# A change to a kernel

A Trainium2 kernel in raw Bass. Each change is traced through the code before it is run; then its result is given, and at the end why.

## The inputs

The reference program's inputs, by name, type and shape:

~~~text
L0_attn_x: float32 [32, 512, 256]
L0_attn_Wq: float32 [256, 256]
L0_attn_bq: float32 [256]
L0_attn_Wk: float32 [256, 256]
L0_attn_bk: float32 [256]
L0_attn_Wv: float32 [256, 256]
L0_attn_bv: float32 [256]
L0_attn_Wo: float32 [256, 256]
L0_attn_bo: float32 [256]
L0_ffn_ln_gamma: float32 [256]
L0_ffn_ln_beta: float32 [256]
L0_ffn_fc1_q: int32 [256, 1024]
L0_ffn_fc1_scales: float32 [2, 1024]
L0_ffn_fc1_bias: float32 [1024]
L0_ffn_fc2_q: int32 [1024, 256]
L0_ffn_fc2_scales: float32 [8, 256]
L0_ffn_fc2_bias: float32 [256]
~~~

## The kernel

This version passes the check below. Parts that the changes do not touch are left out, as marked.

~~~python
from contextlib import ExitStack
import concourse.bass as bass
from concourse import mybir
import numpy as np
F32 = mybir.dt.float32
F32R = mybir.dt.float32r
I32 = mybir.dt.int32
ALU = mybir.AluOpType
ACT = mybir.ActivationFunctionType
P = 128
EPS = 1e-5
class Event:
    def __init__(self, sem, per, step=1, early=0):
        self.sem, self.per, self.step, self.early = sem, per, step, early
    def done(self, instruction):
        return instruction.then_inc(self.sem, self.step)
    def value(self, batch, k):
        return (batch + self.early) * (self.per * self.step) + (k + 1) * self.step
class Waiter:
# ... lines 20 to 24 left out
    def need(self, event, shift=0, k=None):
        k = event.per - 1 if k is None else k
        if self.known.get((id(event), shift), -1) >= k:
            return
        self.known[(id(event), shift)] = k
        value = event.value(self.i + shift, k)
        if not isinstance(value, int) or value > 0:
            self.engine.wait_ge(event.sem, value)
def build(nc, x, wq_t, bq, wk_t, bk, wv_t, bv, wo_t, bo, gamma, beta, q1, sc1, b1, q2, sc2, b2, out):
    B, S, D = x.shape
    F = q1.shape[1]
    HEADS = 16
    HD = D // HEADS
    C = S // P
    T = D // P
    HT = HEADS // T
# ... lines 41 to 46 stand in the diff
    out_v = out.rearrange("b (c p) d -> b p c d", p=P)
    with ExitStack() as ctx:
        def sb(name, shape, dtype=F32):
            return ctx.enter_context(nc.sbuf_tensor(name, shape, dtype))
        def bank(name):
            return ctx.enter_context(nc.psum_tensor(name, [P, 512], F32))
        def sem(name):
            return ctx.enter_context(nc.semaphore(name))
        w_hi = {n: sb(f"w{n}_hi", [P, T, D], F32R) for n in "qkvo"}
        w_lo = {n: sb(f"w{n}_lo", [P, T, D], F32R) for n in "qkvo"}
        w1_hi, w1_lo = sb("w1_hi", [P, T, F], F32R), sb("w1_lo", [P, T, F], F32R)
# ... lines 58 to 66 stand in the diff
        bias_qkm = sb("bias_qkm", [P, 2, T])
        bias_qk1 = sb("bias_qk1", [P, 2, T])
        bias_1 = sb("bias_1", [P, FT])
        bias_1in = sb("bias_1in", [P, FT])
        gamma_c, beta_c, bv_c = sb("gamma_c", [P, T]), sb("beta_c", [P, T]), sb("bv_c", [P, T])
        bias_o = sb("bias_o", [P, D])
        bias_2 = sb("bias_2", [P, D])
        x_in = sb("x_in", [P, C, D])
        xb = sb("xb", [P, C, D])
        x_hat = sb("x_hat", [P, C, D])
        xt_hi, xt_lo = sb("xt_hi", [P, T, S], F32R), sb("xt_lo", [P, T, S], F32R)
# ... lines 78 to 91 stand in the diff
        s_hi, s_lo = sb("s_hi", [P, FT, S], F32R), sb("s_lo", [P, FT, S], F32R)
        stats1, stats2 = sb("stats1", [P, C, 6]), sb("stats2", [P, C, 6])
        mv1, mv2 = sb("mv1", [P, C, 2]), sb("mv2", [P, C, 2])
# ... lines 95 to 114 stand in the diff
        def ev(name, per, **more):
            return Event(sem(name), per, **more)
        load = ev("load", 1, step=16)
        ln1_st = ev("ln1_st", 1)
        ln1_mv = ev("ln1_mv", 1)
        ln1_ve = ev("ln1_ve", 1)
        ln1_r = ev("ln1_r", 1)
        xhat = ev("xhat", 1)
        e_xb = ev("e_xb", 1)
        xt_pe, xt_h, xt_l = ev("xt_pe", T), ev("xt_h", T), ev("xt_l", T)
        qk_pe, qk_exp, qk_clip, phi = ev("qk_pe", 2 * T), ev("qk_exp", 2 * T), ev("qk_clip", 2 * T), ev("phi", 2 * T)
# ... lines 126 to 143 stand in the diff
        store = ev("store", 1, step=16, **F_)
        Waiter.idle = sem("idle")
        p_const, p_dma, p_wdma = sem("p_const"), sem("p_dma"), [sem(f"p_wdma{n}") for n in range(3)]
        p_split_a, p_split_v, p_v, p_pe, p_a = sem("p_split_a"), sem("p_split_v"), sem("p_v"), sem("p_pe"), sem("p_a")
        LAST_READ = {
            "k0": (phi, 0), "q0": (phi, 1), "k1": (phi, 2), "q1": (phi, 3), "v0": (v_sb, 1), "v1": (v_sb, 3),
            "ht0": (ht_l, 0), "ht1": (ht_l, 1), "kt0": (kt_sb, 0), "kt1": (kt_sb, 1), "den0": (den_sb, 0),
            "den1": (den_sb, 1), "z0": (e_out, 0), "z1": (e_out, 1), "wo0": (e_x1, 0), "wo1": (e_x1, 1),
            "xt0": (xt_l, 0), "xt1": (xt_l, 1),
        } | {f"f{j}": (silu, j) for j in range(FT)}
        def batch_shift(use):
            return -1 if use in FFN_USES else 1 if use in ("xt0", "xt1") else 0
        def free_bank(w, use, present):
            n = USES.index(use)
            m = n - 1
            while True:
                earlier = m < 0
                other = USES[m % len(USES)]
                shift = batch_shift(other) - earlier
                exists = other in present or (earlier and not (isinstance(w.i, int) and w.i + shift >= B))
                if USES.index(other) % 3 == USES.index(use) % 3 and exists:
# ... lines 165 to 175 left out
        def pe_projection(e, w, n, m, use, present):
            free_bank(w, use, present)
            cols = slice(m * P, (m + 1) * P)
            last = pe_split3(e, ring_bank(use)[:, :], [
                ((w_hi[n][:, t, cols], w_lo[n][:, t, cols]), (xt_hi[:, t, :], xt_lo[:, t, :])) for t in range(T)])
            qk_pe.done(last)
        def pe_tokens(e, w, n, lhs, use, present, event):
            free_bank(w, use, present)
            for h in range(2):
                toks = slice((2 * int(use[-1]) + h) * P, (2 * int(use[-1]) + h + 1) * P)
                last = pe_split3(e, ring_bank(use)[:, h * D:(h + 1) * D], [
                    ((lhs[0][:, t, toks], lhs[1][:, t, toks]), (w_hi[n][:, t, :], w_lo[n][:, t, :])) for t in range(T)])
            event.done(last)
        def pe_transposes(e, w, src, t, use, present, event):
            free_bank(w, use, present)
            for c in range(C):
                last = e.transpose(ring_bank(use)[:, c * P:(c + 1) * P], src[:, c, t * P:(t + 1) * P], ident[:, :])
            event.done(last)
        def pe_iteration(e, i, A, Fn, N):
            w = Waiter(e, i)
            present = {u for u in USES if (Fn if u in FFN_USES else N if u in ("xt0", "xt1") else A)}
            def x_transposes():
                w.need(xhat, 1)
                for t in range(T):
                    pe_transposes(e, w, x_hat, t, f"xt{t}", present, xt_pe)
            def ffn_in():
                w.need(e_hn2, -1)
                for t in range(T):
                    pe_transposes(e, w, hn2, t, f"ht{t}", present, ht_pe)
            def fc1(j):
                if not Fn:
                    return
                w.need(ht_l, -1)
                free_bank(w, f"f{j}", present)
                cols = slice(j * P, (j + 1) * P)
                f_pe.done(pe_split3(e, ring_bank(f"f{j}")[:, :], [
                    ((w1_hi[:, t, cols], w1_lo[:, t, cols]), (gt_hi[:, t, :], gt_lo[:, t, :])) for t in range(T)]))
            def fc2(n):
                if not Fn:
                    return
                w.need(sh, -1)
                w.need(sl, -1)
                free_bank(w, f"z{n}", present)
                for h in range(2):
                    toks = slice((2 * n + h) * P, (2 * n + h + 1) * P)
                    last = pe_split3(e, ring_bank(f"z{n}")[:, h * D:(h + 1) * D], [
                        ((s_hi[:, j, toks], s_lo[:, j, toks]), (w2_hi[:, j, :], w2_lo[:, j, :])) for j in range(FT)])
                z_pe.done(last)
            def k_transposes(n):
                w.need(phi, 0, 2)
                free_bank(w, f"kt{n}", present)
                for h in range(2):
                    for t in range(T):
                        c = 2 * n + h
                        last = e.transpose(ring_bank(f"kt{n}")[:, (h * T + t) * P:(h * T + t + 1) * P],
                                           phi_k[:, t, c * P:(c + 1) * P], ident[:, :])
# ... lines 232 to 244 stand in the diff
                    w.need(snap, 0, c - 1)
                    e.matmul(num[t][:, c * P:(c + 1) * P], state[:, (c - 1) % 2, t, :], phi_q[:, t, c * P:(c + 1) * P],
                             start=False, stop=False, skip_group_check=True)
            def update_state(c):
                w.need(kt_sb, 0, c // 2)
                w.need(v_sb, 0, c)
                if c:
                    w.need(snap, 0, c - 1)
                else:
                    w.need(snap, -1)
                for t in range(T):
                    last = e.matmul(state_acc[:, t * P:(t + 1) * P], k_tok[:, c, t * P:(t + 1) * P],
                                    v_pad[:, c, t * HT // 2:(t + 1) * HT // 2, 0:4:3, :],
                                    start=(c == 0 and t == 0), stop=True, skip_group_check=True)
                upd_pe.done(last)
            def values(u):
# ... lines 261 to 265 left out
                for odd in range(2):
                    for pair in range(HT // 2):
                        last = e.matmul(
                            num[t][32 * pair:32 * pair + 32, c * P:(c + 1) * P],
                            v_pad[:, c, t * HT // 2 + pair, 2 * odd:2 * odd + 2, :],
                            probs[u % 2][:, 2 * pair + odd, :],
                            start=(c == 0 and odd == 0), stop=(odd == 1), skip_group_check=True)
                av_pe.done(last)
            def denominator(t):
                w.need(qkcum, 0, t)
                free_bank(w, f"den{t}", present)
                den_pe.done(e.matmul(ring_bank(f"den{t}")[:, :], head_ones[:, :], qk[:, t, :], start=True, stop=True))
            if A:
                w.need(xt_l)
# ... lines 280 to 289 stand in the diff
                k_transposes(0)
                k_transposes(1)
            fc1(2)
            if A:
                update_state(0)
                scores(0)
                denominator(0)
            fc1(3)
            if A:
                scores(1)
                values(0)
                denominator(1)
            for u in range(2, U):
                if u < 6:
                    fc1(u + 2)
                if A:
                    if u % T == 0 and u // T < C - 1:
                        update_state(u // T)
# ... lines 308 to 313 stand in the diff
            fc2(0)
            if A:
# ... lines 316 to 323 stand in the diff
            for c in range(C):
                last = e.bn_stats(stats1[:, c, :], x_in[:, c, :])
            ln1_st.done(last)
            w.alone(ln1_st, s)
            for c in range(C):
                last = e.bn_aggr(mv1[:, c, :], stats1[:, c, :])
            ln1_mv.done(last)
            w.need(ln1_mv, s)
            ln1_ve.done(e.tensor_scalar(ve1[:, :], mv1[:, :, 1], EPS, None, ALU.add))
        def ve_x_hat(e, w, s):
            w.need(ln1_r, s)
            w.need(xt_pe, s - 1)
            for c in range(C):
                last = e.tensor_scalar(x_hat[:, c, :], x_in[:, c, :], mv1[:, c, 0:1], rstd1[:, c:c + 1],
                                       ALU.subtract, ALU.mult)
            xhat.done(last)
        def ve_lo(e, w, bank_, hi, lo, t, hi_event, shift, event):
            w.need(hi_event, shift, t)
            event.done(e.tensor_tensor(lo[:, t, :], bank_, hi[:, t, :].bitcast(F32), ALU.subtract))
        def ve_iteration(e, i, A, Fn, N):
            w = Waiter(e, i)
            def features(n):
# ... lines 346 to 348 left out
                    w.need(av_pe, -1)
                else:
                    w.need(sc_pe, -1)
                    w.need(upd_pe, -1)
                dst = phi_q if is_q else phi_k
                phi.done(e.scalar_tensor_tensor(
                    out=dst[:, m, :], in0=ring_bank("kq"[is_q] + str(m))[:, :], scalar=bias_qk1[:, 1 - is_q, m:m + 1],
                    in1=clip[:, n % 2, :], op0=ALU.add, op1=ALU.max))
            def cumulate(t):
                w.need(phi, 0, 2 * t)
# ... lines 359 to 364 stand in the diff
                w.need(sh, -1, j)
                w.need(z_pe, -2)
                sl.done(e.tensor_tensor(s_lo[:, j, :], silu_f[:, j % 2, :], s_hi[:, j, :].bitcast(F32), ALU.subtract))
            def mask(u):
                w.need(sc_pe, 0, u)
                if u >= 2:
# ... lines 371 to 381 stand in the diff
                    w.need(av_pe, 0, T * c - 1)
# ... lines 383 to 389 stand in the diff
                rden.done(e.reciprocal(part, part))
            def final(n):
                w.need(z_pe, -1, n)
                w.need(e_res, -1)
                cs = slice(2 * n, 2 * n + 2)
                e_out.done(e.scalar_tensor_tensor(
                    out=res[:, cs, :], in0=ring_bank(f"z{n}")[:, :].rearrange("p (c d) -> p c d", c=2), scalar=0.5,
                    in1=res[:, cs, :], op0=ALU.mult, op1=ALU.add))
            if A:
                for n in range(4):
                    features(n)
# ... lines 401 to 414 stand in the diff
                snapshot(0)
                mask(0)
            ffn_lo(2)
            if A:
                mask(1)
                reciprocals(0, 0)
            if N:
                ve_norm_x(e, w, 1)
            ffn_lo(3)
            for u in range(2, U):
                if A:
                    mask(u)
                    if u % T == 1 and u // T < C - 1:
                        snapshot(u // T)
                    reciprocals(*divmod(u - 1, C))
                if u < 6:
# ... lines 431 to 436 stand in the diff
                w.need(rden)
                for t in range(T):
                    attn.done(e.tensor_tensor(qk[:, t, :], num[t][:, :], qk[:, t, :], ALU.mult))
                for t in range(T):
                    ve_lo(e, w, qk[:, t, :], gt_hi, gt_lo, t, at_h, 0, at_l)
            if Fn:
                final(0)
            if A:
                w.need(e_xb)
                w.need(e_res, -1)
                for n in range(2):
                    w.need(wo_pe, 0, n)
                    cs = slice(2 * n, 2 * n + 2)
                    e_x1.done(e.tensor_tensor(x1[:, cs, :], ring_bank(f"wo{n}")[:, :].rearrange("p (c d) -> p c d", c=2),
                                              xb[:, cs, :], ALU.add))
                w.need(e_x1)
                for c in range(C):
                    last = e.bn_stats(stats2[:, c, :], x1[:, c, :])
                ln2_v.done(last)
                w.alone(ln2_v, 0, 0)
                for c in range(C):
                    last = e.bn_aggr(mv2[:, c, :], stats2[:, c, :])
                ln2_v.done(last)
                w.need(ln2_v, 0, 1)
                ln2_v.done(e.tensor_scalar(tiny[:, 0, :], mv2[:, :, 1], EPS, None, ALU.add))
                w.need(ln2_p, 0, 0)
                ln2_v.done(e.tensor_tensor(tiny[:, 2, :], tiny[:, 1, :], tiny[:, 1, :], ALU.mult))
                w.need(ln2_v, 0, 3)
# ... lines 465 to 484 stand in the diff
            w = Waiter(e, i)
            def transposed_hi(use, t, pe_event, hi, shift, event):
                w.need(pe_event, shift, t)
                event.done(e.activation(hi[:, t, :], ring_bank(use)[:, :], ACT.Copy))
            def ffn(j):
                if not Fn:
                    return
                w.need(f_pe, -1, j)
                if j >= 2:
                    w.need(sl, -1, j - 2)
                else:
                    w.need(sl, -2)
                silu.done(e.activation(silu_f[:, j % 2, :], ring_bank(f"f{j}")[:, :], ACT.Silu, bias=bias_1[:, j:j + 1]))
# ... lines 498 to 503 stand in the diff
                    w.need(qk_pe, 0, n)
                    if n >= 2:
                        w.need(phi, 0, n - 2)
                    else:
                        w.need(phi, -1)
                    part = clip[:, n % 2, :]
                    qk_clip.done(e.activation(part, ring_bank("kq"[is_q] + str(m))[:, :], ACT.Relu,
# ... lines 511 to 516 stand in the diff
                        w.need(av_pe, -1)
                    h = c % 2
                    v_sb.done(e.activation(
# ... lines 520 to 536 stand in the diff
                    w.need(kt_pe, 0, n)
                    w.need(upd_pe, -1)
                    kt_sb.done(e.activation(k_tok[:, 2 * n:2 * n + 2, :],
                                            ring_bank(f"kt{n}")[:, :].rearrange("p (c d) -> p c d", c=2), ACT.Copy))
            ffn(2)
            if A:
                w.need(den_pe, 0, 0)
                den_sb.done(e.activation(qk[:, 0, :], ring_bank("den0")[:, :], ACT.Copy))
            ffn(3)
            if A:
                w.need(den_pe, 0, 1)
# ... lines 548 to 562 stand in the diff
            ln1_r.done(e.tensor_tensor(rstd1[:, :], ve1[:, :], minus_half[:, :], ALU.pow))
        def po_xb(e, w, s):
            w.need(load, s)
            w.need(e_x1, s - 1)
            e_xb.done(e.tensor_tensor(xb[:, :, :], x_in[:, :, :], bias_o[:, None, :].to_broadcast([P, C, D]), ALU.add))
        def po_iteration(e, i, A, Fn, N):
            w = Waiter(e, i)
            if A:
                for t in range(T):
# ... lines 572 to 577 stand in the diff
                w.need(ln2_v, 0, 2)
                ln2_p.done(e.tensor_tensor(tiny[:, 1, :], tiny[:, 0, :], minus_half[:, :], ALU.pow))
                w.need(ln2_v, 0, 5)
# ... lines 581 to 592 stand in the diff
            load.done(e.dma_start(x_in[:, :, :], x_v[batch]))
        def sp_iteration(e, i, A, Fn, N, N2):
            w = Waiter(e, i)
            if N2:
                sp_load(e, w, 2, i + 2)
            if Fn:
                w.need(e_out, -1)
                store.done(e.dma_start(out_v[i - 1], res[:, :, :]))
        def run(e, iteration, **kinds):
            iteration(e, 0, True, False, True)
# ... lines 603 to 606 left out
        def early(e, *events):
            for v in events:
                e.sem_inc(v.sem, v.per * v.step)
        block = ctx.enter_context(nc.Block())
        WORDER = "kqvo"
        def stage_of(n):
            return stage_qkvo[n][:, 0:T, 0:D]
        @block.sync
        def _(e):
            e.dma_start(x_in[:, :, :], x_v[0]).then_inc(load.sem, 16)
            src = {"q": wq_t, "k": wk_t, "v": wv_t, "o": wo_t}
# ... lines 618 to 629 stand in the diff
            sp_iteration(e, 0, True, False, True, True)
            with e.Fori(1, B - 2) as i:
                sp_iteration(e, i, True, True, True, True)
            sp_iteration(e, B - 2, True, True, True, False)
            sp_iteration(e, B - 1, True, True, False, False)
            sp_iteration(e, B, False, True, False, False)
            e.wait_ge(store.sem, store.value(B - 1, 0))
        @block.scalar
        def _(e):
            with nc.allow_non_contiguous_dma("small bias vectors, a feature per partition"):
                for dst, src in ((bias_qk[:, 0, :], bq), (bias_qk[:, 1, :], bk), (gamma_c[:, :], gamma),
                                 (beta_c[:, :], beta), (bv_c[:, :], bv), (bias_1in[:, :], b1)):
                    e.dma_start(dst, src.rearrange("(t p) -> p t", p=P)).then_inc(p_dma, 16)
            e.dma_start(bias_o[:, :], bo.rearrange("(a d) -> a d", a=1).to_broadcast([P, D])).then_inc(p_dma, 16)
            e.dma_start(bias_2[:, :], b2.rearrange("(a d) -> a d", a=1).to_broadcast([P, D])).then_inc(p_dma, 16)
            e.wait_ge(p_wdma[0], 16 * len(WORDER))
            for n in WORDER:
                e.activation(w_hi[n][:, :, :], stage_of(n), ACT.Copy).then_inc(p_split_a, 1)
            for t in range(T):
                transposed = ring_bank(f"xt{t}")
# ... lines 650 to 663 stand in the diff
            e.wait_ge(p_const, 6)
            n = 6
            def select(ap, compare, base, pattern, mult, fill):
                nonlocal n
                e.affine_select(out=ap, in_=ap, compare_op=compare, fill=fill, base=base, pattern=pattern,
                                channel_multiplier=mult).then_inc(p_const, 1)
                n += 1
                e.wait_ge(p_const, n)
            select(ident[:, :], ALU.not_equal, 0, [[-1, P]], 1, 1.0)
# ... lines 673 to 693 stand in the diff
            e.tensor_scalar(bias_qk1[:, :, :], bias_qk[:, :, :], 1.0, None, ALU.add).then_inc(p_v, 1)
            e.tensor_scalar(bias_qkm[:, :, :], bias_qk[:, :, :], -1.0, None, ALU.mult).then_inc(p_v, 1)
            e.tensor_scalar(bias_2[:, :], bias_2[:, :], 0.5, None, ALU.mult).then_inc(p_v, 1)
            w = Waiter(e, -1)
            ve_norm_x(e, w, 1)
            ve_x_hat(e, w, 1)
            for k, n in enumerate(WORDER):
                e.wait_ge(p_split_a, k + 1)
                e.tensor_tensor(w_lo[n][:, :, :], stage_of(n), w_hi[n][:, :, :].bitcast(F32), ALU.subtract)\
# ... lines 703 to 733 stand in the diff
            e.wait_ge(p_const, 7)
            w = Waiter(e, -1)
            w.need(xhat, 1)
            for t in range(T):
                for c in range(C):
                    last = e.transpose(ring_bank(f"xt{t}")[:, c * P:(c + 1) * P], x_hat[:, c, t * P:(t + 1) * P],
                                       ident[:, :])
                xt_pe.done(last)
            e.wait_ge(p_split_v, 5)
# ... lines 743 to 753 stand in the diff
            e.wait_ge(p_v, 9)
            e.wait_ge(p_const, CONSTS)
            early(e, ht_pe, f_pe, z_pe)
            run(e, pe_iteration)
_INS = ["x", "wq_t", "bq", "wk_t", "bk", "wv_t", "bv", "wo_t", "bo", "gamma", "beta", "q1", "sc1", "b1", "q2", "sc2", "b2"]
def kernel(L0_attn_x, L0_attn_Wq, L0_attn_bq, L0_attn_Wk, L0_attn_bk, L0_attn_Wv, L0_attn_bv, L0_attn_Wo, L0_attn_bo,
           L0_ffn_ln_gamma, L0_ffn_ln_beta, L0_ffn_fc1_q, L0_ffn_fc1_scales, L0_ffn_fc1_bias,
           L0_ffn_fc2_q, L0_ffn_fc2_scales, L0_ffn_fc2_bias):
    import concourse.bacc as bacc
# ... lines 763 to 778 left out
~~~

## The check

Each version is built for the chip and then run in the instruction-level simulator with its race detector on. The run must end, and the outputs must be finite and agree with the reference within bounds. A version can fail by a data race, a semaphore race, a deadlock, NaN or inf, wrong values, a read of memory that it has not written, or a refusal by the build. The simulator fills memory that was never written with NaN and refuses most reads of bytes that still belong to an earlier tile.

## Change 1, to the kernel above

~~~diff
--- before.py
+++ after.py
@@ -41,6 +41,7 @@
     FT = F // P
     HALF = P // 2
     U = C * T
+    HV = HT // 2
     G1, G2 = sc1.shape[0], sc2.shape[0]
     assert D == 2 * P and S == 4 * P and HD == 16 and G1 == T and G2 == FT
     x_v = x.rearrange("b (c p) d -> b p c d", p=P)
@@ -58,9 +59,9 @@
         w2_hi, w2_lo = sb("w2_hi", [P, FT, D], F32R), sb("w2_lo", [P, FT, D], F32R)
         ident = sb("ident", [P, P])
         head_ones = sb("head_ones", [P, P])
-        state_mask = sb("state_mask", [P, T, P])
-        causal = sb("causal", [P, 2, HALF])
-        head_col = sb("head_col", [P, HT])
+        causal = sb("causal", [P, P])
+        head_col = sb("head_col", [P, HV])
+        head_one = sb("head_one", [P, HT])
         ones = sb("ones", [P, 1])
         minus_half = sb("minus_half", [P, C])
         bias_qk = sb("bias_qk", [P, 2, T])
@@ -78,14 +79,14 @@
         clip = sb("clip", [P, 2, S])
         phi_q, phi_k = sb("phi_q", [P, T, S]), sb("phi_k", [P, T, S])
         qk = sb("qk", [P, T, S])
-        q_heads = sb("q_heads", [P, T, HT, S])
+        qh_hi, qh_lo = sb("qh_hi", [P, T, HV, S], F32R), sb("qh_lo", [P, T, HV, S], F32R)
+        k_hi, k_lo = sb("k_hi", [P, T, S], F32R), sb("k_lo", [P, T, S], F32R)
         k_tok = sb("k_tok", [P, C, D])
         v_pad = sb("v_pad", [P, C, HT * T // 2, 4, HD])
         probs = [sb(f"probs{n}", [P, HT, P]) for n in range(2)]
         state = sb("state", [P, 2, T, P])
         gt_hi, gt_lo = sb("gt_hi", [P, T, S], F32R), sb("gt_lo", [P, T, S], F32R)
         x1 = sb("x1", [P, C, D])
-        hn = sb("hn", [P, C, D])
         hn2 = sb("hn2", [P, C, D])
         res = sb("res", [P, C, D])
         silu_f = sb("silu_f", [P, 2, S])
@@ -95,20 +96,21 @@
         ve1, rstd1 = sb("ve1", [P, C]), sb("rstd1", [P, C])
         tiny = sb("tiny", [P, 6, C])
         stage_qkvo = {n: t for n, t in zip("qkvo", (phi_q, phi_k, k_tok, x1))}
-        stage = q_heads[:, :, :, :].rearrange("p t h s -> p (t h s)")
-        N1, N2 = T * F, FT * D
-        q1_i = stage[:, 0:N1].bitcast(I32).rearrange("p (g n) -> p g n", g=T)
-        sc1_b = stage[:, N1:2 * N1].rearrange("p (g n) -> p g n", g=T)
-        q2_i = stage[:, 2 * N1:2 * N1 + N2].bitcast(I32).rearrange("p (g n) -> p g n", g=FT)
-        sc2_b = stage[:, 2 * N1 + N2:2 * (N1 + N2)].rearrange("p (g n) -> p g n", g=FT)
-        w1_f = stage[:, 0:N1].rearrange("p (g n) -> p g n", g=T)
-        w2_f = stage[:, 2 * N1:2 * N1 + N2].rearrange("p (g n) -> p g n", g=FT)
+        def flat(tile_):
+            return tile_[:].rearrange("p a n -> p (a n)")
+        def groups(ap, n):
+            return ap.rearrange("p (g n) -> p g n", n=n)
+        v_flat = v_pad[:, :, :, :, :].rearrange("p c r a x -> p (c r a x)")
+        w1_f = [v_flat[:, t * F:(t + 1) * F] for t in range(T)]
+        w1_raw = [flat(probs[0]), flat(hn2)]
+        w2_f = [groups(flat(qk), D), groups(flat(res), D)]
+        sc2_b = [groups(flat(clip), D), groups(flat(silu_f), D)]
         num = [bank(f"num{t}") for t in range(T)]
         state_acc = bank("state_acc")
-        sc_a, sc_b = bank("sc_a"), bank("sc_b")
+        sc = [bank(f"sc{r}") for r in range(2)]
         ring = [bank(f"ring{n}") for n in range(3)]
-        USES = (["k0", "q0", "k1", "q1", "v0", "v1", "ht0", "ht1", "f0", "f1", "kt0", "kt1", "f2",
-                 "den0", "f3", "den1", "f4", "f5", "f6", "f7", "z0", "wo0", "wo1", "xt0", "xt1", "z1"])
+        USES = ["k0", "q0", "k1", "q1", "ht0", "ht1", "v0", "v1", "f0", "f1", "kt0", "kt1", "f2",
+                "den0", "f3", "den1", "f4", "f5", "f6", "f7", "xt0", "xt1", "z0", "wo0", "wo1", "z1"]
         FFN_USES = {"ht0", "ht1", "z0", "z1"} | {f"f{j}" for j in range(FT)}
         def ring_bank(use):
             return ring[USES.index(use) % 3]
@@ -126,18 +128,18 @@
         v_pe, v_sb = ev("v_pe", C // 2), ev("v_sb", C)
         kt_pe, kt_sb = ev("kt_pe", C // 2), ev("kt_sb", C // 2)
         kcum, qkcum = ev("kcum", T), ev("qkcum", T)
-        qh0, qh1 = ev("qh0", 1), ev("qh1", 1)
+        e_kh, e_kl, e_qh, e_ql = ev("e_kh", T), ev("e_kl", T), ev("e_qh", T), ev("e_ql", T)
         sc_pe, masked = ev("sc_pe", U), ev("masked", 2 * U)
         upd_pe, snap = ev("upd_pe", C - 1), ev("snap", C - 1)
         av_pe = ev("av_pe", U)
         den_pe, den_sb, rden = ev("den_pe", T), ev("den_sb", T), ev("rden", U)
         attn, at_h, at_l = ev("attn", T), ev("at_h", T), ev("at_l", T)
         wo_pe, e_x1 = ev("wo_pe", C // 2), ev("e_x1", C // 2)
-        ln2_v = ev("ln2_v", 6)
+        ln2_v = ev("ln2_v", 7)
         ln2_p = ev("ln2_p", 2)
-        e_hn, e_hn2 = ev("e_hn", 1), ev("e_hn2", 1)
-        res_a, e_res = ev("res_a", 1), ev("e_res", 1)
+        e_hn2 = ev("e_hn2", 1)
         F_ = dict(early=1)
+        e_hn, res_a, e_res = ev("e_hn", 1, **F_), ev("res_a", 1, **F_), ev("e_res", 1, **F_)
         ht_pe, ht_h, ht_l = ev("ht_pe", T, **F_), ev("ht_h", T, **F_), ev("ht_l", T, **F_)
         f_pe, silu, sh, sl = ev("f_pe", FT, **F_), ev("silu", FT, **F_), ev("sh", FT, **F_), ev("sl", FT, **F_)
         z_pe, e_out = ev("z_pe", C // 2, **F_), ev("e_out", C // 2, **F_)
@@ -232,13 +234,16 @@
                 kt_pe.done(last)
             def scores(u):
                 c, t = divmod(u, T)
-                w.need((qh0, qh1)[t])
+                w.need(e_kl, 0, t)
+                w.need(e_ql, 0, t)
                 w.need(masked, *((0, 2 * u - 1) if u else (-1, 2 * U - 1)))
-                lo, hi = slice(c * P, c * P + HALF), slice(c * P + HALF, (c + 1) * P)
-                k_lo, k_hi = phi_k[:, t, lo], phi_k[:, t, hi]
-                e.matmul(sc_a[0:HALF, :], k_lo, q_heads[:, t, :, lo], start=True, stop=True)
-                e.matmul(sc_b[HALF:P, :], k_hi, q_heads[:, t, :, hi], start=True, stop=True)
-                sc_pe.done(e.matmul(sc_b[0:HALF, :], k_lo, q_heads[:, t, :, hi], start=True, stop=True))
+                toks = slice(c * P, (c + 1) * P)
+                for n, (ks, qs) in enumerate(((k_hi, qh_hi), (k_hi, qh_lo), (k_lo, qh_hi))):
+                    for r in range(2):
+                        half = slice(r * HALF, (r + 1) * HALF)
+                        last = e.matmul(sc[r][:, :], ks[half, t, toks], qs[half, t, :, toks],
+                                        start=(n == 0), stop=(n == 2))
+                sc_pe.done(last)
             def from_state(u):
                 c, t = divmod(u, T)
                 if c:
@@ -280,10 +285,11 @@
                 for m in range(T):
                     pe_projection(e, w, "k", m, f"k{m}", present)
                     pe_projection(e, w, "q", m, f"q{m}", present)
+            if Fn:
+                ffn_in()
+            if A:
                 for n in range(2):
                     pe_tokens(e, w, "v", (xt_hi, xt_lo), f"v{n}", present, v_pe)
-            if Fn:
-                ffn_in()
             fc1(0)
             fc1(1)
             if A:
@@ -308,6 +314,8 @@
                     scores(u)
                     from_state(u - 1)
                     values(u - 1)
+                if N and u == 6:
+                    x_transposes()
             if A:
                 from_state(U - 1)
                 values(U - 1)
@@ -316,8 +324,6 @@
                 w.need(at_l)
                 for n in range(2):
                     pe_tokens(e, w, "o", (gt_hi, gt_lo), f"wo{n}", present, wo_pe)
-            if N:
-                x_transposes()
             fc2(1)
         def ve_norm_x(e, w, s):
             w.need(load, s)
@@ -359,6 +365,16 @@
                 w.need(attn, -1)
                 kcum.done(e.tensor_tensor_scan(qk[:, t, :], ones[:, 0:1].to_broadcast([P, S]), phi_k[:, t, :], 0.0,
                                                ALU.mult, ALU.add))
+            def split_lo(t):
+                w.need(sc_pe, -1)
+                w.need(e_kh, 0, t)
+                e_kl.done(e.tensor_tensor(k_lo[:, t, :], phi_k[:, t, :], k_hi[:, t, :].bitcast(F32), ALU.subtract))
+                w.need(e_qh, 0, t)
+                for v in range(HV):
+                    last = e.scalar_tensor_tensor(
+                        out=qh_lo[:, t, v, :], in0=phi_q[:, t, :], scalar=head_col[:, v:v + 1],
+                        in1=qh_hi[:, t, v, :].bitcast(F32), op0=ALU.mult, op1=ALU.subtract)
+                e_ql.done(last)
             def ffn_lo(j):
                 if not Fn:
                     return
@@ -371,11 +387,10 @@
                     w.need(av_pe, 0, u - 2)
                 else:
                     w.need(av_pe, -1)
-                pr = probs[u % 2]
-                for bank_, rows, qs, m in ((sc_a, HALF, slice(0, HALF), 0), (sc_b, P, slice(HALF, P), 1)):
+                for r in range(2):
                     masked.done(e.tensor_tensor(
-                        pr[0:rows, :, qs], bank_[0:rows, :].rearrange("p (h q) -> p h q", h=HT),
-                        causal[0:rows, m, None, :].to_broadcast([rows, HT, HALF]), ALU.mult))
+                        probs[u % 2][:, r * HV:(r + 1) * HV, :], sc[r][:, :].rearrange("p (h q) -> p h q", h=HV),
+                        causal[:, None, :].to_broadcast([P, HV, P]), ALU.mult))
             def snapshot(c):
                 w.need(upd_pe, 0, c)
                 if c >= 2:
@@ -383,7 +398,7 @@
                 else:
                     w.need(av_pe, -1)
                 snap.done(e.tensor_tensor(state[:, c % 2, :, :], state_acc[:, 0:T * P].rearrange("p (t f) -> p t f", t=T),
-                                          state_mask[:, :, :], ALU.mult))
+                                          head_ones[:, None, :].to_broadcast([P, T, P]), ALU.mult))
             def reciprocals(t, n):
                 w.need(den_sb, 0, t)
                 part = qk[:, t, n * P:(n + 1) * P]
@@ -401,14 +416,16 @@
             if Fn:
                 for t in range(T):
                     ve_lo(e, w, ring_bank(f"ht{t}")[:, :], gt_hi, gt_lo, t, ht_h, -1, ht_l)
-            if A:
-                w.need(phi, 0, 1)
-                w.need(sc_pe, -1)
-                for h in range(HT):
-                    last = e.tensor_scalar(q_heads[:, 0, h, :], phi_q[:, 0, :], head_col[:, h:h + 1], None, ALU.mult)
-                qh0.done(last)
+                w.need(store, -2)
+                for c in range(C):
+                    last = e.tensor_scalar(res[:, c, :], x1[:, c, :], mv2[:, c, 0:1], tiny[:, 1, c:c + 1],
+                                           ALU.subtract, ALU.mult)
+                e_hn.done(last)
+            if A:
                 cumulate(0)
+                split_lo(0)
                 cumulate(1)
+                split_lo(1)
             ffn_lo(0)
             ffn_lo(1)
             if A:
@@ -431,6 +448,9 @@
                     ffn_lo(u + 2)
                 if N and u == 3:
                     ve_x_hat(e, w, 1)
+            if N:
+                for t in range(T):
+                    ve_lo(e, w, ring_bank(f"xt{t}")[:, :], xt_hi, xt_lo, t, xt_h, 1, xt_l)
             if A:
                 reciprocals(T - 1, C - 1)
                 w.need(av_pe)
@@ -465,20 +485,14 @@
                 ln2_v.done(e.tensor_tensor(tiny[:, 2, :], tiny[:, 2, :], mv2[:, :, 1], ALU.mult))
                 w.need(ln2_v, 0, 4)
                 ln2_v.done(e.tensor_scalar(tiny[:, 3, :], tiny[:, 2, :], EPS, None, ALU.add))
-                w.need(e_res, -1)
-                for c in range(C):
-                    last = e.tensor_scalar(hn[:, c, :], x1[:, c, :], mv2[:, c, 0:1], tiny[:, 1, c:c + 1],
-                                           ALU.subtract, ALU.mult)
-                e_hn.done(last)
-                w.need(e_hn)
                 w.need(ln2_p, 0, 1)
+                ln2_v.done(e.tensor_tensor(tiny[:, 5, :], tiny[:, 4, :], tiny[:, 1, :], ALU.mult))
+                w.need(ln2_v)
                 w.need(ht_pe, -1)
                 for c in range(C):
-                    last = e.tensor_scalar(hn2[:, c, :], hn[:, c, :], tiny[:, 4, c:c + 1], None, ALU.mult)
+                    last = e.tensor_scalar(hn2[:, c, :], x1[:, c, :], mv2[:, c, 0:1], tiny[:, 5, c:c + 1],
+                                           ALU.subtract, ALU.mult)
                 e_hn2.done(last)
-            if N:
-                for t in range(T):
-                    ve_lo(e, w, ring_bank(f"xt{t}")[:, :], xt_hi, xt_lo, t, xt_h, 1, xt_l)
             if Fn:
                 final(1)
         def ac_iteration(e, i, A, Fn, N):
@@ -498,6 +512,13 @@
                 w.need(silu, -1, j)
                 w.need(z_pe, -2)
                 sh.done(e.activation(s_hi[:, j, :], silu_f[:, j % 2, :], ACT.Copy))
+            def split_hi(t):
+                w.need(sc_pe, -1)
+                w.need(phi, 0, 2 * t + 1)
+                e_kh.done(e.activation(k_hi[:, t, :], phi_k[:, t, :], ACT.Copy))
+                for v in range(HV):
+                    last = e.activation(qh_hi[:, t, v, :], phi_q[:, t, :], ACT.Copy, scale=head_col[:, v:v + 1])
+                e_qh.done(last)
             if A:
                 for n in range(4):
                     m, is_q = n // 2, n % 2
@@ -511,6 +532,12 @@
                                               bias=bias_qkm[:, 1 - is_q, m:m + 1], scale=-1.0))
                     w.need(qk_clip, 0, n)
                     qk_exp.done(e.activation(part, part, ACT.Exp, scale=-1.0))
+            if Fn:
+                for t in range(T):
+                    w.need(wo_pe, -1)
+                    transposed_hi(f"ht{t}", t, ht_pe, gt_hi, -1, ht_h)
+            if A:
+                split_hi(0)
                 for c in range(C):
                     w.need(v_pe, 0, c // 2)
                     if c == 0:
@@ -520,17 +547,9 @@
                         v_pad[:, c, :, 0:4:3, :],
                         ring_bank(f"v{c // 2}")[:, h * D:(h + 1) * D].rearrange("p (r a x) -> p r a x", a=2, x=HD),
                         ACT.Copy))
-            if Fn:
-                for t in range(T):
-                    w.need(wo_pe, -1)
-                    transposed_hi(f"ht{t}", t, ht_pe, gt_hi, -1, ht_h)
-            if A:
-                w.need(phi, 0, 3)
-                w.need(sc_pe, -1)
-                for h in range(HT):
-                    last = e.activation(q_heads[:, 1, h, :], phi_q[:, 1, :], ACT.Copy, scale=head_col[:, h:h + 1])
-                qh1.done(last)
             ffn(0)
+            if A:
+                split_hi(1)
             ffn(1)
             if A:
                 for n in range(2):
@@ -548,15 +567,15 @@
                 den_sb.done(e.activation(qk[:, 1, :], ring_bank("den1")[:, :], ACT.Copy))
             for j in range(4, FT):
                 ffn(j)
+            if N:
+                for t in range(T):
+                    w.need(v_pe, 0)
+                    transposed_hi(f"xt{t}", t, xt_pe, xt_hi, 1, xt_h)
             if A:
                 for t in range(T):
                     w.need(attn, 0, t)
                     w.need(f_pe, -1)
                     at_h.done(e.activation(gt_hi[:, t, :], qk[:, t, :], ACT.Copy))
-            if N:
-                for t in range(T):
-                    w.need(v_pe, 0)
-                    transposed_hi(f"xt{t}", t, xt_pe, xt_hi, 1, xt_h)
         def po_norm(e, w, s):
             w.need(ln1_ve, s)
             w.need(xhat, s - 1)
@@ -572,6 +591,11 @@
                     w.need(kcum, 0, t)
                     w.need(phi, 0, 2 * t + 1)
                     qkcum.done(e.tensor_tensor(qk[:, t, :], qk[:, t, :], phi_q[:, t, :], ALU.mult))
+            if Fn:
+                w.need(e_hn, -1)
+                res_a.done(e.tensor_tensor(res[:, :, :], x1[:, :, :], res[:, :, :], ALU.add))
+                w.need(res_a, -1)
+                e_res.done(e.tensor_tensor(res[:, :, :], res[:, :, :], bias_2[:, None, :].to_broadcast([P, C, D]), ALU.add))
             if N:
                 po_norm(e, w, 1)
             if A:
@@ -581,12 +605,6 @@
                 ln2_p.done(e.tensor_tensor(tiny[:, 4, :], tiny[:, 3, :], minus_half[:, :], ALU.pow))
             if N:
                 po_xb(e, w, 1)
-            if A:
-                w.need(e_hn)
-                w.need(store, -1)
-                res_a.done(e.tensor_tensor(res[:, :, :], x1[:, :, :], hn[:, :, :], ALU.add))
-                w.need(res_a)
-                e_res.done(e.tensor_tensor(res[:, :, :], res[:, :, :], bias_2[:, None, :].to_broadcast([P, C, D]), ALU.add))
         def sp_load(e, w, s, batch):
             w.need(xhat, s - 1)
             w.need(e_xb, s - 1)
@@ -618,12 +636,15 @@
             for n in WORDER:
                 e.dma_start(stage_qkvo[n][:, 0:T, 0:D] if n in "qk" else stage_qkvo[n][:, 0:T, :],
                             src[n].rearrange("(t p) n -> p t n", p=P)).then_inc(p_wdma[0], 16)
-            e.dma_start(q1_i, q1.rearrange("(t p) n -> p t n", p=P)).then_inc(p_wdma[1], 16)
-            for g in range(G1):
-                e.dma_start(sc1_b[:, g, :], sc1[g:g + 1, :].to_broadcast([P, F])).then_inc(p_wdma[1], 16)
-            e.dma_start(q2_i, q2.rearrange("(t p) n -> p t n", p=P)).then_inc(p_wdma[2], 16)
-            for g in range(G2):
-                e.dma_start(sc2_b[:, g, :], sc2[g:g + 1, :].to_broadcast([P, D])).then_inc(p_wdma[2], 16)
+            for t in range(T):
+                e.dma_start(w1_f[t].bitcast(I32), q1[t * P:(t + 1) * P, :]).then_inc(p_wdma[1], 16)
+                e.dma_start(w1_raw[t], sc1[t:t + 1, :].to_broadcast([P, F])).then_inc(p_wdma[1], 16)
+            for n in range(2):
+                e.dma_start(w2_f[n].bitcast(I32), q2[n * F // 2:(n + 1) * F // 2, :].rearrange("(g p) n -> p g n", p=P))\
+                    .then_inc(p_wdma[2], 16)
+                for g in range(FT // 2):
+                    e.dma_start(sc2_b[n][:, g, :], sc2[n * FT // 2 + g:n * FT // 2 + g + 1, :].to_broadcast([P, D]))\
+                        .then_inc(p_wdma[2], 16)
             early(e, store)
             w = Waiter(e, -1)
             sp_load(e, w, 2, 1)
@@ -650,14 +671,16 @@
                 e.wait_ge(xt_pe.sem, t + 1)
                 xt_h.done(e.activation(xt_hi[:, t, :], transposed[:, :], ACT.Copy))
             e.wait_ge(p_v, 5)
-            e.activation(w1_hi[:, :, :], w1_f, ACT.Copy).then_inc(p_split_a, 1)
+            for t in range(T):
+                e.activation(w1_hi[:, t, :], w1_f[t], ACT.Copy).then_inc(p_split_a, 1)
             e.wait_ge(p_v, 7)
-            e.activation(w2_hi[:, :, :], w2_f, ACT.Copy).then_inc(p_split_a, 1)
+            for n in range(2):
+                e.activation(w2_hi[:, n * FT // 2:(n + 1) * FT // 2, :], w2_f[n], ACT.Copy).then_inc(p_split_a, 1)
             early(e, ht_h, silu, sh)
             run(e, ac_iteration)
         @block.gpsimd
         def _(e):
-            for tile_, value in ((ident, 0.0), (head_ones, 1.0), (causal, 1.0), (head_col, 1.0)):
+            for tile_, value in ((ident, 0.0), (head_ones, 1.0), (causal, 1.0), (head_one, 1.0)):
                 e.memset(tile_[:], value).then_inc(p_const, 1)
             e.memset(ones[:, :], 1.0).then_inc(p_const, 1)
             e.memset(minus_half[:, :], -0.5).then_inc(p_const, 1)
@@ -673,21 +696,19 @@
             blocks = head_ones[:, :].rearrange("p (h x) -> p h x", x=HD)
             select(blocks, ALU.is_ge, 0, [[-HD, HT], [0, HD]], 1, 0.0)
             select(blocks, ALU.is_ge, HD - 1, [[HD, HT], [0, HD]], -1, 0.0)
-            select(head_col[:, :], ALU.is_ge, 0, [[-HD, HT]], 1, 0.0)
-            select(head_col[:, :], ALU.is_ge, HD - 1, [[HD, HT]], -1, 0.0)
-            select(causal[:, 0, :], ALU.is_ge, 0, [[1, HALF]], -1, 0.0)
-            select(causal[:, 1, :], ALU.is_ge, HALF, [[1, HALF]], -1, 0.0)
-            for t in range(T):
-                e.tensor_copy(state_mask[:, t, :], head_ones[:, :]).then_inc(p_const, 1)
-            e.memset(probs[0][:, :, :], 0.0).then_inc(p_const, 1)
-            e.memset(probs[1][:, :, :], 0.0).then_inc(p_const, 1)
+            select(head_one[:, :], ALU.is_ge, 0, [[-HD, HT]], 1, 0.0)
+            select(head_one[:, :], ALU.is_ge, HD - 1, [[HD, HT]], -1, 0.0)
+            select(causal[:, :], ALU.is_ge, 0, [[1, P]], -1, 0.0)
+            e.tensor_tensor(head_col[:, :], head_one[:, 0:HV], head_one[:, HV:HT], ALU.add).then_inc(p_const, 1)
+            e.wait_ge(p_split_v, 7)
             e.memset(v_pad[:, :, :, :, :], 0.0).then_inc(p_const, 1)
             w = Waiter(e, -1)
             po_norm(e, w, 1)
             e.wait_ge(p_v, 9)
             po_xb(e, w, 1)
+            early(e, res_a, e_res)
             run(e, po_iteration)
-        CONSTS = 6 + 7 + T + 3
+        CONSTS = 6 + 6 + 1 + 1
         @block.vector
         def _(e):
             e.wait_ge(p_dma, 16 * 8)
@@ -703,31 +724,43 @@
                     .then_inc(p_split_v, 1)
             for t in range(T):
                 ve_lo(e, w, ring_bank(f"xt{t}")[:, :], xt_hi, xt_lo, t, xt_h, 1, xt_l)
-            e.wait_ge(p_wdma[1], 16 * (1 + G1))
-            e.tensor_copy(w1_f, q1_i).then_inc(p_v, 1)
+            e.wait_ge(p_wdma[1], 16 * 2 * T)
+            for t in range(T):
+                last = e.tensor_copy(w1_f[t], w1_f[t].bitcast(I32))
+            last.then_inc(p_v, 1)
             e.wait_ge(p_v, 4)
-            e.scalar_tensor_tensor(out=sc1_b, in0=w1_f, scalar=-128.0, in1=sc1_b, op0=ALU.add, op1=ALU.mult)\
-                .then_inc(p_split_v, 1)
+            for t in range(T):
+                last = e.scalar_tensor_tensor(out=w1_raw[t], in0=w1_f[t], scalar=-128.0, in1=w1_raw[t],
+                                              op0=ALU.add, op1=ALU.mult)
+            last.then_inc(p_split_v, 1)
             e.wait_ge(p_split_v, 5)
             for t in range(T):
-                last = e.tensor_scalar(w1_f[:, t, :], sc1_b[:, t, :], gamma_c[:, t:t + 1], None, ALU.mult)
+                last = e.tensor_scalar(w1_f[t], w1_raw[t], gamma_c[:, t:t + 1], None, ALU.mult)
             last.then_inc(p_v, 1)
-            e.wait_ge(p_wdma[2], 16 * (1 + G2))
-            e.tensor_copy(w2_f, q2_i).then_inc(p_v, 1)
+            e.wait_ge(p_wdma[2], 16 * (2 + G2))
+            for n in range(2):
+                last = e.tensor_copy(w2_f[n], w2_f[n].bitcast(I32))
+            last.then_inc(p_v, 1)
             e.wait_ge(p_v, 6)
-            e.scalar_tensor_tensor(out=w2_f, in0=w2_f, scalar=-128.0, in1=sc2_b, op0=ALU.add, op1=ALU.mult)\
-                .then_inc(p_v, 1)
-            e.wait_ge(p_split_a, 5)
-            e.tensor_tensor(w1_lo[:, :, :], w1_f, w1_hi[:, :, :].bitcast(F32), ALU.subtract).then_inc(p_split_v, 1)
-            e.wait_ge(p_split_a, 6)
-            e.tensor_tensor(w2_lo[:, :, :], w2_f, w2_hi[:, :, :].bitcast(F32), ALU.subtract).then_inc(p_split_v, 1)
+            for n in range(2):
+                last = e.scalar_tensor_tensor(out=w2_f[n], in0=w2_f[n], scalar=-128.0, in1=sc2_b[n],
+                                              op0=ALU.add, op1=ALU.mult)
+            last.then_inc(p_v, 1)
+            for t in range(T):
+                e.wait_ge(p_split_a, 5 + t)
+                last = e.tensor_tensor(w1_lo[:, t, :], w1_f[t], w1_hi[:, t, :].bitcast(F32), ALU.subtract)
+            last.then_inc(p_split_v, 1)
+            for n in range(2):
+                e.wait_ge(p_split_a, 7 + n)
+                rows = slice(n * FT // 2, (n + 1) * FT // 2)
+                last = e.tensor_tensor(w2_lo[:, rows, :], w2_f[n], w2_hi[:, rows, :].bitcast(F32), ALU.subtract)
+            last.then_inc(p_split_v, 1)
             e.wait_ge(p_pe, 1)
-            e.tensor_tensor(bias_1[:, :], sc_a[:, 0:FT], bias_1in[:, :], ALU.add).then_inc(p_v, 1)
+            e.tensor_tensor(bias_1[:, :], sc[0][:, 0:FT], bias_1in[:, :], ALU.add).then_inc(p_v, 1)
             e.wait_ge(p_pe, 2)
-            e.tensor_tensor(bias_o[:, :], sc_b[:, 0:D], bias_o[:, :], ALU.add).then_inc(p_v, 1)
-            e.wait_ge(p_const, CONSTS)
+            e.tensor_tensor(bias_o[:, :], sc[1][:, 0:D], bias_o[:, :], ALU.add).then_inc(p_v, 1)
             e.wait_ge(p_v, 9)
-            early(e, ht_l, sl, e_out)
+            early(e, ht_l, sl, e_out, e_hn)
             run(e, ve_iteration)
         @block.tensor
         def _(e):
@@ -743,11 +776,11 @@
             e.wait_ge(p_dma, 16 * 8)
             for j in range(FT):
                 for t in range(T):
-                    last = e.matmul(sc_a[:, j:j + 1], sc1_b[:, t, j * P:(j + 1) * P], beta_c[:, t:t + 1],
+                    last = e.matmul(sc[0][:, j:j + 1], w1_raw[t][:, j * P:(j + 1) * P], beta_c[:, t:t + 1],
                                     start=(t == 0), stop=(t == T - 1))
             last.then_inc(p_pe, 1)
             for t in range(T):
-                last = e.matmul(sc_b[:, 0:D], bv_c[:, t:t + 1].to_broadcast([P, P]), stage_of("o")[:, t, :],
+                last = e.matmul(sc[1][:, 0:D], bv_c[:, t:t + 1].to_broadcast([P, P]), stage_of("o")[:, t, :],
                                 start=(t == 0), stop=(t == T - 1))
             last.then_inc(p_pe, 1)
             e.wait_ge(p_split_v, 7)
~~~

### Trace

1. Inventory, in diff order.
 - Setup: `HV = HT // 2` = 4. `state_mask`, `hn`, `q_heads` go. `causal` becomes [P,P], `head_col` [P,HV], `head_one` [P,HT]. `qh_hi/lo` and `k_hi/lo` are new.
 - Staging: weights now load into `v_pad`, `probs[0]`, `hn2`, `qk`, `res`, `clip`, `silu_f` instead of `q_heads`.
 - Banks: `sc_a`, `sc_b` become `sc[0..1]`; `USES` is reordered.
 - Events: `e_kh/e_kl/e_qh/e_ql` replace `qh0/qh1`; `ln2_v` has 7 counts; `e_hn`, `res_a`, `e_res` become `early=1`.
 - Tensor iteration: split `scores`; `ffn_in` before the values; `x_transposes` at u == 6.
 - Vector iteration: `split_lo`, a two-half `mask`, a new snapshot mask, `res` written at the start of the next iteration, `tiny[:,5]`, earlier `xt_lo`.
 - Scalar iteration: `split_hi`, moved `ht` and `xt` copies. Pool iteration: residual sums moved.
 - Prologues: new DMAs on sync, new splits, Pool constants with `e.wait_ge(p_split_v, 7)`, `CONSTS = 6 + 6 + 1 + 1`, and the Vector wait on `CONSTS` removed.

2. SBUF space. With D=256, S=512, F=1024, KiB per partition are: weights 48; ident, head_ones, causal 1.5; bias_o, bias_2 2; x_in, xb, x_hat, xt 20; clip, phi, qk 16; qh 32; k_hi/lo 8; k_tok 4; v_pad 8; probs 8; state 2; gt 8; x1, hn2, res, silu_f 16; s 32. The sum is 205.5 KiB = 210,432 bytes. The small tiles add about 600 bytes, or about 800 if each is padded to 32. That is about 211,230 against the roughly 208 KiB (212,992) that the Trainium skill's SBUF page calls usable on trn2. It fits, narrowly.

3. Staging shapes. `v_flat` has 4*8*4*16 = 2048 elements, two slices of 1024. `probs[0]` has 8*128 = 1024 and `hn2` 4*256 = 1024, each one `[P, F]`. `qk`, `res`, `clip`, `silu_f` have 1024 each, viewed as 4 groups of 256. Every view matches its DMA. The DMA counts are 2*T = 4 on `p_wdma[1]` and 2 + 8 on `p_wdma[2]`, which equal the two waits.

4. PSUM: num 2, state_acc 1, sc 2, ring 3 = 8 banks. `scores` sends row half r to `sc[r]`, so the two row tiles never share a bank. Each group starts at n=0 and stops at n=2 in its own bank.

5. `CONSTS`. Six memsets, then selects: ident, two on `blocks`, two on `head_one`, one on `causal`. That is 12. The `head_col` add makes 13 and the `v_pad` memset 14. The constant is 14, so the count agrees. `select` waits for its own increment, so `head_one` is complete when the add reads it.

6. Does the removed Vector wait on `CONSTS` leave `head_col` or `causal` unordered? The tensor queue still has `e.wait_ge(p_const, CONSTS)` before `run`. Scalar reads `head_col` only after `w.need(qk_pe, 0, n)`; Vector reads it after `e_qh`, and `causal` after `sc_pe`. Each of those follows tensor work issued after that wait, so the chain orders them.

7. Next, the memset of `v_pad`, which now also holds `w1_f`. Its guard is `e.wait_ge(p_split_v, 7)` on Pool. Increments of `p_split_v`: four in the `WORDER` loop, one at the `w1_raw` multiply (5), one at `w1_lo` (6), one at `w2_lo` (7). All seven are on Vector. As a guard for the data it is sufficient: `w1_lo` itself follows `p_split_a` for `w1_hi`.

8. What stands behind that wait on Pool? In order: `e.wait_ge(p_split_v, 7)`, `e.memset(v_pad...)`, `w = Waiter(e, -1)`, `po_norm(e, w, 1)`. `po_norm` ends with `ln1_r.done(e.tensor_tensor(rstd1..., ALU.pow))`. So batch 0's `ln1_r` comes only after `p_split_v` has reached 7.

9. What does Vector do before its first increment of `p_split_v`? Its prologue runs `e.wait_ge(p_dma, 16 * 8)`, the three bias scalings on `p_v`, `ve_norm_x(e, w, 1)`, then `ve_x_hat(e, w, 1)`, and only then `for k, n in enumerate(WORDER):` with its `.then_inc(p_split_v, 1)`. `ve_x_hat` opens with `w.need(ln1_r, s)`. With i = -1 and shift 1, `event.value(0, 0)` = 0*1 + 1 = 1, which is above 0, so `wait_ge(ln1_r.sem, 1)` is emitted.

10. Could `ln1_r` reach 1 otherwise? The `early` lists are `store`; `ht_h, silu, sh`; `res_a, e_res`; `ht_l, sl, e_out, e_hn`; `ht_pe, f_pe, z_pe`. None holds `ln1_r`. Its only `done` is in `po_norm`, called in Pool's prologue after the wait and in Pool's iterations after that. Could `p_split_v` reach 7 from another engine? Scalar increments `p_split_a` and, by its DMAs, `p_dma`; tensor `p_pe`; and sync the other DMA semaphores. No.

11. The state reached: Pool has `p_const` at 13 and waits for `p_split_v` >= 7, whose value is 0. Vector has finished `ln1_ve` and waits for `ln1_r` >= 1, whose value is 0. Scalar may finish the four `w_hi` splits, then waits on `xt_pe`. Tensor waits on `xhat`, which Vector cannot give. Sync's next load waits on `xhat` as well. In the version before, Pool's memset had no wait in front, so `po_norm` followed freely; the added wait closes the cycle.

12. Remaining places. `ln2_v` has stats, aggr, add, two multiplies, add, multiply = 7. `e_hn` with early=1 starts at 1; at i=0 `Fn` is False, so no residual is needed, and `w.need(e_res, -1)`, with `e_res` also early=1, asks for 1, which `early` supplies. `w.need(store, -2)` at i=1 asks for 16, which `early(e, store)` supplies. `probs` no longer needs zeros, since `mask` writes all 8 heads by 128 columns. None of these is reached before the prologue stops.

13. Weighing. No build refusal or earlier bad access appeared in the printed lines. The cycle of steps 8 to 10 does not depend on timing: each wait precedes the other's increment in its own queue's program order. The forecast is a deadlock in the prologue, Pool on `p_split_v` and Vector on `ln1_r`, before any output is written.

Verdict before the run: it deadlocks (chance of passing: 2 in 100).

### Result

The version deadlocked.

~~~text
DeadlockException: Deadlock detected!
simulate(): machine quiescent with 41 timeline(s) still parked — deadlock:
  core 0 I-1270: parked on SemWait { wait: SyncWait { sync_type: semaphore, id: 105, ant_name: Some("xhat"), wait_mode: sem_ge_imm, wait_value: Some(1), wait_reg: None }, receive_overhead_ns: 29 }
  core 0 I-129: parked on SemWait { wait: SyncWait { sync_type: semaphore, id: 107, ant_name: Some("xt_pe"), wait_mode: sem_ge_imm, wait_value: Some(1), wait_reg: None }, receive_overhead_ns: 8 }
[cut]
~~~

## Trying a fix

Steps 8 to 11 found this fault. The message's `xhat` and `xt_pe` waits at 1 are the Tensor and Scalar victims; the rest is cut. A repair can let `po_norm` signal `ln1_r` before Pool waits for `p_split_v` 7. The guard on `w1_f` in `v_pad` must stay, so both lines move together.

~~~diff
--- before.py
+++ after.py
@@ -701,8 +701,8 @@
             select(causal[:, :], ALU.is_ge, 0, [[1, P]], -1, 0.0)
             e.tensor_tensor(head_col[:, :], head_one[:, 0:HV], head_one[:, HV:HT], ALU.add).then_inc(p_const, 1)
+            w = Waiter(e, -1)
+            po_norm(e, w, 1)
             e.wait_ge(p_split_v, 7)
             e.memset(v_pad[:, :, :, :, :], 0.0).then_inc(p_const, 1)
-            w = Waiter(e, -1)
-            po_norm(e, w, 1)
             e.wait_ge(p_v, 9)
             po_xb(e, w, 1)
~~~

`po_norm` needs only `ln1_ve` and the settled `minus_half`, so Vector gets `ln1_r` and can raise `p_split_v` to 7. The memset still follows every reader of the weights staged in `v_pad`, and Tensor's final wait for `CONSTS` still orders it before Scalar writes `v_pad`. No count or size changes. The remaining risk is a fault in the reordered iterations or the staging that the early stop hid; their printed waits and bank order appear consistent. Chance of passing: 85 in 100.

The patched version passed the check.

The run confirms that the check's deadlock is gone and that nothing it had hidden fails the check; the patched version was not run on a chip. The patch cures the fault: `po_norm` can signal first, and the memset of `v_pad` keeps its guard, `e.wait_ge(p_split_v, 7)`. It adds no wait and gives up no part of the change. The printed code shows no other place to mend.

## Why change 1 failed

The deciding rule is in the code: each engine issues in program order, and each wait precedes the other engine's increment. Before the change, Pool's memset had no wait for another engine in front of it, so batch 0's `ln1_r` depended on no weight split. A chip would hang too (not run): the Trainium skill's page on debugging hangs lists unsatisfiable semaphore waits as a cause.

The trace in hindsight. The forecast was right. Steps 8 to 10 decided it, and step 11 foretold the waits that the message prints. The pass of the patched version, which keeps the space, staging, bank and residual changes, bears out the conclusions of steps 2 to 6 and 12 for the check, not for the chip. No second fault showed.

To carry over. When a change adds a wait to an engine's queue, as reused staging memory did here, list what that engine still has to signal behind the new wait, and check whether the increments that the wait counts need any of it first, directly or through another engine.
